# Reordering the work within each pipeline slot on the tensor and scalar engines, with the output stage moved one slot later

A Trainium2 kernel in raw Bass, reviewed for correctness before it was run.

## The reference

~~~python
import numpy as np
import jax
import jax.numpy as jnp
def _softmax(x, axis=-1):
    return jax.nn.softmax(x, axis=axis)
def _gelu(x):
    return jax.nn.gelu(x, approximate=True)
def _silu(x):
    return jax.nn.silu(x)
def _sigmoid(x):
    return jax.nn.sigmoid(x)
def _layernorm(x, axis=-1, eps=1e-5):
    m = jnp.mean(x, axis=axis, keepdims=True)
    v = jnp.var(x, axis=axis, keepdims=True)
    return (x - m) / jnp.sqrt(v + eps)
def _scatter_add(tgt, idx, src, axis=0):
    return tgt.at[idx].add(src)
def _segment_sum(src, seg, n):
    return jax.ops.segment_sum(src, seg, n)
kernel_name = 'mk_rec_standalone_d1_rec_e25b9a'
def setup_inputs(seed: int = 0):
    np.random.seed(seed)
    _w = jnp.asarray
    def _rec_inputs():
        import jax
        import jax.numpy as jnp
        _rk = jax.random.key(seed)
        r_X = jax.random.uniform(jax.random.fold_in(_rk, 1), (16384, 39), jnp.float32, 0.0, 9999)
        r_sparse_idx = jnp.stack([jax.random.randint(jax.random.fold_in(jax.random.fold_in(_rk, 2), 0), (16384,), 0, 10000, jnp.int32), jax.random.randint(jax.random.fold_in(jax.random.fold_in(_rk, 2), 1), (16384,), 0, 10000, jnp.int32), jax.random.randint(jax.random.fold_in(jax.random.fold_in(_rk, 2), 2), (16384,), 0, 10000, jnp.int32), jax.random.randint(jax.random.fold_in(jax.random.fold_in(_rk, 2), 3), (16384,), 0, 10000, jnp.int32), jax.random.randint(jax.random.fold_in(jax.random.fold_in(_rk, 2), 4), (16384,), 0, 10000, jnp.int32), jax.random.randint(jax.random.fold_in(jax.random.fold_in(_rk, 2), 5), (16384,), 0, 10000, jnp.int32), jax.random.randint(jax.random.fold_in(jax.random.fold_in(_rk, 2), 6), (16384,), 0, 10000, jnp.int32), jax.random.randint(jax.random.fold_in(jax.random.fold_in(_rk, 2), 7), (16384,), 0, 10000, jnp.int32), jax.random.randint(jax.random.fold_in(jax.random.fold_in(_rk, 2), 8), (16384,), 0, 10000, jnp.int32), jax.random.randint(jax.random.fold_in(jax.random.fold_in(_rk, 2), 9), (16384,), 0, 10000, jnp.int32), jax.random.randint(jax.random.fold_in(jax.random.fold_in(_rk, 2), 10), (16384,), 0, 10000, jnp.int32), jax.random.randint(jax.random.fold_in(jax.random.fold_in(_rk, 2), 11), (16384,), 0, 10000, jnp.int32), jax.random.randint(jax.random.fold_in(jax.random.fold_in(_rk, 2), 12), (16384,), 0, 10000, jnp.int32), jax.random.randint(jax.random.fold_in(jax.random.fold_in(_rk, 2), 13), (16384,), 0, 10000, jnp.int32), jax.random.randint(jax.random.fold_in(jax.random.fold_in(_rk, 2), 14), (16384,), 0, 10000, jnp.int32), jax.random.randint(jax.random.fold_in(jax.random.fold_in(_rk, 2), 15), (16384,), 0, 10000, jnp.int32), jax.random.randint(jax.random.fold_in(jax.random.fold_in(_rk, 2), 16), (16384,), 0, 10000, jnp.int32), jax.random.randint(jax.random.fold_in(jax.random.fold_in(_rk, 2), 17), (16384,), 0, 10000, jnp.int32), jax.random.randint(jax.random.fold_in(jax.random.fold_in(_rk, 2), 18), (16384,), 0, 10000, jnp.int32), jax.random.randint(jax.random.fold_in(jax.random.fold_in(_rk, 2), 19), (16384,), 0, 9999, jnp.int32), jax.random.randint(jax.random.fold_in(jax.random.fold_in(_rk, 2), 20), (16384,), 0, 10000, jnp.int32), jax.random.randint(jax.random.fold_in(jax.random.fold_in(_rk, 2), 21), (16384,), 0, 10000, jnp.int32), jax.random.randint(jax.random.fold_in(jax.random.fold_in(_rk, 2), 22), (16384,), 0, 10000, jnp.int32), jax.random.randint(jax.random.fold_in(jax.random.fold_in(_rk, 2), 23), (16384,), 0, 10000, jnp.int32), jax.random.randint(jax.random.fold_in(jax.random.fold_in(_rk, 2), 24), (16384,), 0, 10000, jnp.int32), jax.random.randint(jax.random.fold_in(jax.random.fold_in(_rk, 2), 25), (16384,), 0, 10000, jnp.int32)], axis=1)
        return r_X, r_sparse_idx
    r_X, r_sparse_idx = _rec_inputs()
    def _L0_rec_setup():
        import jax, jax.numpy as jnp
        import numpy as np
        B = 32768
        N_SPARSE = 26
        N_DENSE = 13
        VOCAB = 10000
        E = 64
        H = 2
        L = 3
        DH = E // H
        DNN_IN = N_DENSE + N_SPARSE * E
        H1, H2 = (256, 128)
        def _split_heads(x):
            b, f, _ = x.shape
            return jnp.moveaxis(x.reshape(b, f, H, DH), 2, 0)
        def _interacting_layer(att, wq, wk, wv, wres):
            q = _split_heads(jnp.einsum('bfe,eo->bfo', att, wq))
            k = _split_heads(jnp.einsum('bfe,eo->bfo', att, wk))
            v = _split_heads(jnp.einsum('bfe,eo->bfo', att, wv))
            scores = jnp.einsum('hbik,hbjk->hbij', q, k)
            attn = jax.nn.softmax(scores, axis=-1)
            out = jnp.einsum('hbij,hbjd->hbid', attn, v)
            b, f = (att.shape[0], att.shape[1])
            out = jnp.moveaxis(out, 0, 2).reshape(b, f, E)
            out = out + jnp.einsum('bfe,eo->bfo', att, wres)
            return jax.nn.relu(out)
        key = jax.random.key(seed)
        ks = jax.random.split(key, 12)
        sparse_idx = jax.random.randint(ks[0], (B, N_SPARSE), 0, VOCAB, dtype=jnp.int32)
        dense = jax.random.uniform(ks[1], (B, N_DENSE), dtype=jnp.float32)
        X = jnp.concatenate([sparse_idx.astype(jnp.float32), dense], axis=1)
        emb_tables = jax.random.normal(ks[2], (N_SPARSE, VOCAB, E), dtype=jnp.float32)
        Wq = jax.random.normal(ks[3], (L, E, E), dtype=jnp.float32) * 0.05
        Wk = jax.random.normal(ks[4], (L, E, E), dtype=jnp.float32) * 0.05
        Wv = jax.random.normal(ks[5], (L, E, E), dtype=jnp.float32) * 0.05
        Wres = jax.random.normal(ks[6], (L, E, E), dtype=jnp.float32) * 0.05
        dnn_W1 = jax.random.normal(ks[7], (DNN_IN, H1), dtype=jnp.float32) * 0.0001
        dnn_b1 = jnp.zeros((H1,), dtype=jnp.float32)
        dnn_W2 = jax.random.normal(ks[8], (H1, H2), dtype=jnp.float32) * 0.0001
        dnn_b2 = jnp.zeros((H2,), dtype=jnp.float32)
        out_W = jax.random.normal(ks[9], (N_SPARSE * E + H2, 1), dtype=jnp.float32) * 1e-05
        lin_W = jax.random.normal(ks[10], (N_SPARSE + N_DENSE, 1), dtype=jnp.float32) * 1e-05
        lin_b = jnp.zeros((1,), dtype=jnp.float32)
        return {'X': X, 'sparse_idx': sparse_idx, 'emb_tables': emb_tables, 'Wq': Wq, 'Wk': Wk, 'Wv': Wv, 'Wres': Wres, 'dnn_W1': dnn_W1, 'dnn_b1': dnn_b1, 'dnn_W2': dnn_W2, 'dnn_b2': dnn_b2, 'out_W': out_W, 'lin_W': lin_W, 'lin_b': lin_b}
    _L0_rec_all = _L0_rec_setup()
    _L0_rec_in = {k: v for k, v in _L0_rec_all.items() if k in ('emb_tables', 'Wq', 'Wk', 'Wv', 'Wres', 'dnn_W1', 'dnn_b1', 'dnn_W2', 'dnn_b2', 'out_W', 'lin_W', 'lin_b', )}
    del _L0_rec_all
    return {
        "r_X": r_X,
        "r_sparse_idx": r_sparse_idx,
        "L0_rec_emb_tables": _L0_rec_in["emb_tables"],
        "L0_rec_Wq": _L0_rec_in["Wq"],
        "L0_rec_Wk": _L0_rec_in["Wk"],
        "L0_rec_Wv": _L0_rec_in["Wv"],
        "L0_rec_Wres": _L0_rec_in["Wres"],
        "L0_rec_dnn_W1": _L0_rec_in["dnn_W1"],
        "L0_rec_dnn_b1": _L0_rec_in["dnn_b1"],
        "L0_rec_dnn_W2": _L0_rec_in["dnn_W2"],
        "L0_rec_dnn_b2": _L0_rec_in["dnn_b2"],
        "L0_rec_out_W": _L0_rec_in["out_W"],
        "L0_rec_lin_W": _L0_rec_in["lin_W"],
        "L0_rec_lin_b": _L0_rec_in["lin_b"],
    }
def reference(r_X, r_sparse_idx, L0_rec_emb_tables, L0_rec_Wq, L0_rec_Wk, L0_rec_Wv, L0_rec_Wres, L0_rec_dnn_W1, L0_rec_dnn_b1, L0_rec_dnn_W2, L0_rec_dnn_b2, L0_rec_out_W, L0_rec_lin_W, L0_rec_lin_b):
    import jax
    import jax.numpy as jnp
    def _L0_rec_ref(X, sparse_idx, emb_tables, Wq, Wk, Wv, Wres, dnn_W1, dnn_b1, dnn_W2, dnn_b2, out_W, lin_W, lin_b):
        import jax, jax.numpy as jnp
        import numpy as np
        B = 32768
        N_SPARSE = 26
        N_DENSE = 13
        VOCAB = 10000
        E = 64
        H = 2
        L = 3
        DH = E // H
        DNN_IN = N_DENSE + N_SPARSE * E
        H1, H2 = (256, 128)
        def _split_heads(x):
            b, f, _ = x.shape
            return jnp.moveaxis(x.reshape(b, f, H, DH), 2, 0)
        def _interacting_layer(att, wq, wk, wv, wres):
            q = _split_heads(jnp.einsum('bfe,eo->bfo', att, wq))
            k = _split_heads(jnp.einsum('bfe,eo->bfo', att, wk))
            v = _split_heads(jnp.einsum('bfe,eo->bfo', att, wv))
            scores = jnp.einsum('hbik,hbjk->hbij', q, k)
            attn = jax.nn.softmax(scores, axis=-1)
            out = jnp.einsum('hbij,hbjd->hbid', attn, v)
            b, f = (att.shape[0], att.shape[1])
            out = jnp.moveaxis(out, 0, 2).reshape(b, f, E)
            out = out + jnp.einsum('bfe,eo->bfo', att, wres)
            return jax.nn.relu(out)
        logit = jax.nn.relu(X @ lin_W + lin_b)
        emb = emb_tables[jnp.arange(N_SPARSE), sparse_idx]
        att = emb
        for l in range(L):
            att = _interacting_layer(att, Wq[l], Wk[l], Wv[l], Wres[l])
        att_flat = att.reshape(att.shape[0], -1)
        sparse_flat = emb.reshape(emb.shape[0], -1)
        dense_input = X[:, N_SPARSE:]
        dnn_in = jnp.concatenate([dense_input, sparse_flat], axis=1)
        h = jax.nn.relu(dnn_in @ dnn_W1 + dnn_b1)
        h = jax.nn.relu(h @ dnn_W2 + dnn_b2)
        stack = jnp.concatenate([att_flat, h], axis=-1)
        logit = logit + stack @ out_W
        return jax.nn.sigmoid(logit)
    y = _L0_rec_ref(r_X, r_sparse_idx, L0_rec_emb_tables, L0_rec_Wq, L0_rec_Wk, L0_rec_Wv, L0_rec_Wres, L0_rec_dnn_W1, L0_rec_dnn_b1, L0_rec_dnn_W2, L0_rec_dnn_b2, L0_rec_out_W, L0_rec_lin_W, L0_rec_lin_b)
    return y
_drawn_inputs = setup_inputs
def setup_inputs(seed=0):
    import zlib
    import numpy as np
    out = dict(_drawn_inputs(seed))
    spreads = {'L0_rec_dnn_b1': (0.0, 2.0), 'L0_rec_dnn_b2': (0.0, 2.0)}
    factors = {'r_X': 2.747,
     'L0_rec_emb_tables': 8.0,
     'L0_rec_Wq': 8.0,
     'L0_rec_Wk': 8.0,
     'L0_rec_Wv': 8.0,
     'L0_rec_Wres': 8.0,
     'L0_rec_dnn_W1': 200.0,
     'L0_rec_dnn_W2': 200.0,
     'L0_rec_out_W': 8.0,
     'L0_rec_lin_W': 2.719}
    for name, (base, spread) in spreads.items():
        noise = np.random.default_rng([zlib.crc32(name.encode()), seed]).standard_normal(out[name].shape)
        drawn = base * np.exp(spread * noise) if base else spread * noise
        out[name] = jnp.asarray(drawn.astype(out[name].dtype))
    for name, factor in factors.items():
        out[name] = (out[name] * factor).astype(out[name].dtype)
    return out
~~~

## The kernel before

This version passed the check below.

~~~python
import numpy as np
import concourse.bass as bass
from concourse import mybir
from contextlib import ExitStack
BATCH, FIELDS, DENSE, VOCAB, EMB = 16384, 26, 13, 10000, 64
HEADS, LAYERS, HIDDEN1, HIDDEN2 = 2, 3, 256, 128
FEATURES = FIELDS + DENSE
HD = EMB // HEADS
PE_ROWS = 128
FP = 32
PAIRS = 128
EXAMPLES = 2 * PAIRS
ITERATIONS = BATCH // EXAMPLES
CHUNK = 16
CHUNKS = PAIRS // CHUNK
QUADS = CHUNK // 4
BLOCKS = 4
COLS = CHUNK * FIELDS
QCOLS = 4 * FIELDS
UNITS = LAYERS * CHUNKS
PROJ, SCORE = 3, 2
TURN = CHUNKS - PROJ
VSLOTS = 4
TWINS = FIELDS // 2
PRODUCTS = 2 * (TWINS + 1)
DNN_SLOT, PER_SLOT = TURN, 4
H1_SLOT = DNN_SLOT + -(-PRODUCTS // PER_SLOT) - 1
L2_SLOT, X0_SLOT = H1_SLOT + 1, H1_SLOT + 2
FINAL_SLOT, SUM_SLOT, SIGMOID_SLOT = 1, 2, 3
def interacting_attention_recommender(nc, table, idx, offs, xt, wq, wk, wv, wr, w1, b1, w2, b2,
                                      ow_att, ow_dnn, lw, lb, out):
    fp32, i32 = mybir.dt.float32, mybir.dt.int32
    ALU = mybir.AluOpType
    ACT = mybir.ActivationFunctionType
    AX = mybir.AxisListType.X
    ctx = ExitStack()
    with ctx:
        def sb(name, shape, dt=fp32):
            return ctx.enter_context(nc.sbuf_tensor(name, shape, dt))
        def bank(name):
            return ctx.enter_context(nc.psum_tensor(name, [PE_ROWS, 512], fp32))
        def sem(name):
            return ctx.enter_context(nc.semaphore(name))
        w_att = sb("w_att", [PE_ROWS, LAYERS, 4, PE_ROWS])
        w1_emb = sb("w1_emb", [PE_ROWS, TWINS, HIDDEN1])
        w1_den = sb("w1_den", [DENSE, HIDDEN1])
        w2_sb = sb("w2_sb", [PE_ROWS, 2, HIDDEN2])
        b1_sb = sb("b1_sb", [PE_ROWS, 2])
        b2_sb = sb("b2_sb", [PE_ROWS, 1])
        ow_att_sb = sb("ow_att_sb", [PE_ROWS, FIELDS])
        ow_dnn_sb = sb("ow_dnn_sb", [PE_ROWS, 2, 2])
        lw_sb = sb("lw_sb", [FEATURES, 2, 2])
        lb_sb = sb("lb_sb", [2, 1])
        pick = sb("pick", [PE_ROWS, 2])
        ident = sb("ident", [PE_ROWS, PE_ROWS])
        idx_all = sb("idx_all", [QCOLS, ITERATIONS, PAIRS // 4 * 2], i32)
        offs_sb = sb("offs_sb", [QCOLS, 1], i32)
        idx_now = sb("idx_now", [QCOLS, PAIRS // 4 * 2], i32)
        rows = sb("rows", [QCOLS, PAIRS // 4, PE_ROWS])
        x0 = sb("x0", [PE_ROWS, CHUNKS, CHUNK, FP])
        x_dnn = sb("x_dnn", [PE_ROWS, TWINS, 2, CHUNKS, CHUNK])
        x = sb("x", [PE_ROWS, CHUNKS, CHUNK, FP])
        q_sb = [sb(f"q_sb{i}", [PE_ROWS, CHUNK, FP]) for i in range(2)]
        k_bd = [sb(f"k_bd{i}", [PE_ROWS, CHUNK, BLOCKS, FIELDS]) for i in range(2)]
        v_sb = [sb(f"v_sb{i}", [PE_ROWS, QUADS, PE_ROWS]) for i in range(VSLOTS)]
        e_sb = [sb(f"e_sb{i}", [PE_ROWS, QUADS * BLOCKS, FIELDS]) for i in range(2)]
        pt_sb = sb("pt_sb", [PE_ROWS, QUADS * BLOCKS, FP])
        p_sb = sb("p_sb", [PE_ROWS, QUADS * BLOCKS, FP])
        pt_bd = [sb(f"pt_bd{i}", [PE_ROWS, QUADS * BLOCKS, 4, FP]) for i in range(2)]
        row_max = sb("row_max", [PE_ROWS, QUADS * BLOCKS])
        row_sum = sb("row_sum", [PE_ROWS, QUADS * BLOCKS])
        row_inv = sb("row_inv", [PE_ROWS, QUADS * BLOCKS])
        weighed = sb("weighed", [PE_ROWS, CHUNK, FIELDS])
        att_part = sb("att_part", [PE_ROWS, PAIRS])
        x_den = sb("x_den", [DENSE, 2, PAIRS])
        x_all = sb("x_all", [FEATURES, 2, PAIRS])
        h1 = sb("h1", [PE_ROWS, 2, 2, PAIRS])
        h2 = sb("h2", [PE_ROWS, 2, PAIRS])
        lin = sb("lin", [2, PAIRS])
        logit = sb("logit", [2, PAIRS])
        expneg = sb("expneg", [2, PAIRS])
        denom = sb("denom", [2, PAIRS])
        result = sb("result", [2, PAIRS])
        q_ps, k_ps, v_ps, s_ps, o_ps, t_ps = (bank(n) for n in ("q_ps", "k_ps", "v_ps", "s_ps", "o_ps", "t_ps"))
        d_ps = [bank("d_ps0"), bank("d_ps1")]
        w_zeroed = sem("w_zeroed")
        buf_zeroed = sem("buf_zeroed")
        ident_ready = sem("ident_ready")
        att_w_loaded = sem("att_w_loaded")
        dnn_w_loaded = sem("dnn_w_loaded")
        idx_loaded = sem("idx_loaded")
        idx_ready = sem("idx_ready")
        gathered = [sem(f"gathered{c}") for c in range(CHUNKS)]
        x_den_loaded = sem("x_den_loaded")
        x_all_loaded = sem("x_all_loaded")
        xt_done = sem("xt_done")
        x0_ready = sem("x0_ready")
        q_done, k_done, v_done = sem("q_done"), sem("k_done"), sem("v_done")
        q_ready, k_ready, v_ready = sem("q_ready"), sem("k_ready"), sem("v_ready")
        s_done = sem("s_done")
        max_done, sub_done = sem("max_done"), sem("sub_done")
        exp_done = sem("exp_done")
        sum_done, inv_done, p_ready = sem("sum_done"), sem("inv_done"), sem("p_ready")
        pt_done = sem("pt_done")
        pt_ready = sem("pt_ready")
        o_done = sem("o_done")
        x_ready = sem("x_ready")
        weighed_done, att_done = sem("weighed_done"), sem("att_done")
        dnn_done = sem("dnn_done")
        h1_ready = sem("h1_ready")
        l2_done = sem("l2_done")
        h2_ready = sem("h2_ready")
        final_done = sem("final_done")
        lin_ready, logit_ready, expneg_ready = sem("lin_ready"), sem("logit_ready"), sem("expneg_ready")
        denom_ready, result_ready = sem("denom_ready"), sem("result_ready")
        stored = sem("stored")
        cleared, sp_cleared = sem("cleared"), sem("sp_cleared")
        def unit(it, s):
            n = it * UNITS + s
            return s % UNITS, n, not isinstance(n, int) or 0 <= n < ITERATIONS * UNITS
        def turn(it, s, back=0):
            i = it + (s // UNITS - back)
            return i, not isinstance(i, int) or 0 <= i < ITERATIONS
        def wait(eng, semaphore, value):
            if not isinstance(value, int) or value > 0:
                eng.wait_ge(semaphore, value)
        def over_slots(eng, slot):
            for s in range(-PROJ, TURN):
                slot(0, s)
            with eng.Fori(0, ITERATIONS - 1) as it:
                for s in range(TURN, TURN + UNITS):
                    slot(it, s)
            for s in range(TURN, TURN + UNITS):
                slot(ITERATIONS - 1, s)
        DNN_LOADS = 16 * 14
        block = ctx.enter_context(nc.Block())
        @block.sync
        def _(sp):
            sp.dma_start(idx_all[:, :, :], idx).then_inc(idx_loaded, 16)
            sp.dma_start(offs_sb[:, :], offs).then_inc(idx_loaded, 16)
            sp.wait_ge(w_zeroed, 3)
            for kind, w in enumerate((wq, wk, wv, wr)):
                for e in range(2):
                    half = slice(EMB * e, EMB * e + EMB)
                    sp.dma_start(w_att[half, :, kind, half], w.rearrange("l f o -> f l o")).then_inc(att_w_loaded, 16)
            for e in range(2):
                half = slice(EMB * e, EMB * e + EMB)
                sp.dma_start(w1_emb[half, :, :], w1[DENSE:, :].rearrange("(i t f) o -> t f i o", t=2, f=EMB)[e]).then_inc(dnn_w_loaded, 16)
                sp.dma_start(ow_att_sb[half, :], ow_att).then_inc(dnn_w_loaded, 16)
                sp.dma_start(ow_dnn_sb[:, e, e:e + 1], ow_dnn).then_inc(dnn_w_loaded, 16)
                sp.dma_start(lw_sb[:, e, e:e + 1], lw).then_inc(dnn_w_loaded, 16)
                sp.dma_start(lb_sb[e:e + 1, :], lb).then_inc(dnn_w_loaded, 16)
            sp.dma_start(w1_den[:, :], w1[0:DENSE, :]).then_inc(dnn_w_loaded, 16)
            sp.dma_start(x_den[:, :, :], xt[0, FIELDS:, :, :]).then_inc(x_den_loaded, 16)
            sp.dma_start(w2_sb[:, :, :], w2.rearrange("(k p) o -> p k o", p=PE_ROWS)).then_inc(dnn_w_loaded, 16)
            sp.dma_start(b1_sb[:, :], b1).then_inc(dnn_w_loaded, 16)
            sp.dma_start(b2_sb[:, :], b2).then_inc(dnn_w_loaded, 16)
            sp.dma_start(x_all[:, :, :], xt[0]).then_inc(x_all_loaded, 16)
            def store(it):
                sp.wait_ge(result_ready, it + 1)
                sp.sem_inc(sp_cleared, 1)
                sp.dma_start(out[it], result[:, :]).then_inc(stored, 16)
            with sp.Fori(0, ITERATIONS - 1) as it:
                sp.wait_ge(dnn_done, it + 1)
                sp.sem_inc(sp_cleared, 1)
                sp.dma_start(x_den[:, :, :], xt[it + 1, FIELDS:, :, :]).then_inc(x_den_loaded, 16)
                sp.wait_ge(final_done, it + 1)
                sp.sem_inc(sp_cleared, 1)
                sp.dma_start(x_all[:, :, :], xt[it + 1]).then_inc(x_all_loaded, 16)
                store(it)
            store(ITERATIONS - 1)
            sp.wait_ge(stored, 16 * ITERATIONS)
        @block.gpsimd
        def _(pool):
            pool.memset(w_att[:, :, :, :], 0.0).then_inc(w_zeroed, 1)
            pool.memset(ow_dnn_sb[:, :, :], 0.0).then_inc(w_zeroed, 1)
            pool.memset(lw_sb[:, :, :], 0.0).then_inc(w_zeroed, 1)
            pool.memset(ident[:, :], 0.0).then_inc(ident_ready, 1)
            pool.wait_ge(ident_ready, 1)
            pool.affine_select(out=ident[:, :], in_=ident[:, :], compare_op=ALU.not_equal, fill=1.0,
                               base=0, pattern=[[-1, PE_ROWS]], channel_multiplier=1).then_inc(ident_ready, 1)
            pool.wait_ge(idx_loaded, 32)
            def gather(it, first):
                if not first:
                    for c in range(CHUNKS):
                        pool.wait_ge(gathered[c], it * (16 * 2 * QUADS))
                pool.tensor_tensor(idx_now[:, :], idx_all[:, it, :], offs_sb[:, :].to_broadcast([QCOLS, PAIRS // 4 * 2]),
                                   ALU.add).then_inc(idx_ready, 1)
                pool.wait_ge(idx_ready, it + 1)
                pool.sem_inc(cleared, 1)
                for c in range(CHUNKS):
                    if not first:
                        pool.wait_ge(xt_done, it * CHUNKS + (c + 1 - CHUNKS))
                    pool.sem_inc(cleared, 1)
                    for g in range(c * QUADS, (c + 1) * QUADS):
                        for e in range(2):
                            pool.indirect_dma_start(
                                out=rows[:, g, EMB * e:EMB * e + EMB], out_offset=None, in_=table,
                                in_offset=bass.IndirectOffsetOnAxis(ap=idx_now[:, 2 * g + e:2 * g + e + 1], axis=0),
                            ).then_inc(gathered[c], 16)
            gather(0, True)
            with pool.Fori(1, ITERATIONS) as it:
                gather(it, False)
        @block.tensor
        def _(pe):
            def embed(it, c):
                wait(pe, gathered[c], (it + 1) * (16 * 2 * QUADS))
                wait(pe, x0_ready, it * CHUNKS + c)
                for g in range(QUADS):
                    last = pe.transpose(t_ps[:, g * QCOLS:(g + 1) * QCOLS], rows[:, c * QUADS + g, :], ident[0:QCOLS, 0:QCOLS])
                last.then_inc(xt_done, 1)
            pe.wait_ge(ident_ready, 2)
            pe.wait_ge(att_w_loaded, 16 * 8)
            def slot(it, s):
                if s < TURN:
                    embed(0, s + PROJ)
                u, n, there = unit(it, s + PROJ)
                if there:
                    l, c = divmod(u, CHUNKS)
                    src = x if l else x0
                    if l:
                        wait(pe, x_ready, n + (1 - CHUNKS))
                    else:
                        wait(pe, x0_ready, turn(it, s + PROJ)[0] * CHUNKS + (c + 1))
                    cols = src[:, c, :, 0:FIELDS]
                    wait(pe, q_ready, n)
                    pe.matmul(q_ps[:, 0:COLS], w_att[:, l, 0, :], cols, start=True, stop=True).then_inc(q_done, 1)
                    wait(pe, k_ready, n)
                    pe.matmul(k_ps[:, 0:COLS], w_att[:, l, 1, :], cols, start=True, stop=True).then_inc(k_done, 1)
                    wait(pe, v_ready, n)
                    for g in range(QUADS):
                        last = pe.matmul(v_ps[:, g * PE_ROWS:(g + 1) * PE_ROWS], src[:, c, 4 * g:4 * g + 4, :],
                                         w_att[:, l, 2, :], start=True, stop=True)
                    last.then_inc(v_done, 1)
                u, n, there = unit(it, s + SCORE)
                if there:
                    wait(pe, q_ready, n + 1)
                    wait(pe, k_ready, n + 1)
                    wait(pe, sub_done, n)
                    for p in range(CHUNK):
                        g, a = divmod(p, 4)
                        last = pe.matmul(s_ps[FP * a:FP * a + FP, g * QCOLS:(g + 1) * QCOLS], q_sb[u % 2][:, p, :],
                                         k_bd[u % 2][:, p, :, :], start=True, stop=True)
                    last.then_inc(s_done, 1)
                u, n, there = unit(it, s)
                if there:
                    l, c = divmod(u, CHUNKS)
                    src = x if l else x0
                    wait(pe, x_ready, n)
                    pe.matmul(o_ps[:, 0:COLS], w_att[:, l, 3, :], src[:, c, :, 0:FIELDS], start=True, stop=False,
                              skip_group_check=True)
                    wait(pe, v_ready, n + 1)
                    wait(pe, pt_ready, n + 1)
                    for g in range(QUADS):
                        for b in range(BLOCKS):
                            last = pe.matmul(o_ps[FP * b:FP * b + FP, g * QCOLS:(g + 1) * QCOLS],
                                             v_sb[u % VSLOTS][:, g, HD * b:HD * b + HD],
                                             pt_bd[u % 2][:, g * BLOCKS + b, :, 0:FIELDS], start=False, stop=True,
                                             skip_group_check=True)
                    last.then_inc(o_done, 1)
                i, there = turn(it, s)
                if there and DNN_SLOT <= u <= H1_SLOT:
                    if u == DNN_SLOT:
                        pe.wait_ge(dnn_w_loaded, DNN_LOADS)
                        wait(pe, h1_ready, i)
                        wait(pe, x0_ready, i * CHUNKS + CHUNKS)
                        wait(pe, x_den_loaded, (i + 1) * 16)
                    done = (u - DNN_SLOT) * PER_SLOT
                    for product in range(done, min(done + PER_SLOT, PRODUCTS)):
                        half, t = divmod(product, TWINS + 1)
                        hidden = slice(half * PE_ROWS, (half + 1) * PE_ROWS)
                        if t < TWINS:
                            last = pe.matmul(d_ps[half][:, 0:EXAMPLES], w1_emb[:, t, hidden],
                                             x_dnn[:, t, :, :, :].rearrange("p e c n -> p (e c n)"), start=t == 0, stop=False)
                        else:
                            last = pe.matmul(d_ps[half][:, 0:EXAMPLES], w1_den[:, hidden],
                                             x_den[:, :, :].rearrange("p e n -> p (e n)"), start=False, stop=True)
                    if u == H1_SLOT:
                        last.then_inc(dnn_done, 1)
                if there and u == L2_SLOT:
                    wait(pe, h1_ready, i + 1)
                    wait(pe, logit_ready, i)
                    for k in range(2):
                        last = pe.matmul(t_ps[:, 0:EXAMPLES], w2_sb[:, k, :], h1[:, k, :, :], start=k == 0, stop=k == 1)
                    last.then_inc(l2_done, 1)
                i, there = turn(it, s, back=-1)
                if there and X0_SLOT <= u < X0_SLOT + CHUNKS:
                    if u == X0_SLOT:
                        wait(pe, h2_ready, i)
                    embed(i, u - X0_SLOT)
                i, there = turn(it, s, back=1)
                if there and u == FINAL_SLOT:
                    wait(pe, x_all_loaded, (i + 1) * 16)
                    wait(pe, att_done, (i + 1) * CHUNKS)
                    wait(pe, h2_ready, i + 1)
                    if not isinstance(i, int) or i + 1 < ITERATIONS:
                        wait(pe, x0_ready, i * CHUNKS + 2 * CHUNKS)
                    pe.matmul(t_ps[0:2, PAIRS:2 * PAIRS], pick[:, :], att_part[:, :], start=True, stop=False)
                    for e in range(2):
                        pe.matmul(t_ps[0:2, PAIRS:2 * PAIRS], ow_dnn_sb[:, e, :], h2[:, e, :], start=False, stop=e == 1)
                    for e in range(2):
                        last = pe.matmul(t_ps[0:2, 0:PAIRS], lw_sb[:, e, :], x_all[:, e, :], start=e == 0, stop=e == 1)
                    last.then_inc(final_done, 1)
            over_slots(pe, slot)
        @block.scalar
        def _(act):
            def embed(it, c):
                wait(act, xt_done, it * CHUNKS + (c + 1))
                twins = t_ps[:, 0:COLS].rearrange("p (n i t) -> p t i n", t=2, i=TWINS)
                for e in range(2):
                    for t in range(2):
                        act.activation(x_dnn[EMB * t:EMB * t + EMB, :, e, c, :], twins[EMB * e:EMB * e + EMB, t, :, :], ACT.Copy)
                act.activation(x0[:, c, :, 0:FIELDS], t_ps[:, 0:COLS].rearrange("p (n f) -> p n f", f=FIELDS),
                               ACT.Copy).then_inc(x0_ready, 1)
            act.wait_ge(buf_zeroed, 5)
            def slot(it, s):
                if s < TURN:
                    embed(0, s + PROJ)
                u, n, there = unit(it, s + PROJ)
                if there:
                    wait(act, q_done, n + 1)
                    wait(act, s_done, n - 1)
                    act.activation(q_sb[u % 2][:, :, 0:FIELDS], q_ps[:, 0:COLS].rearrange("p (n f) -> p n f", f=FIELDS),
                                   ACT.Copy).then_inc(q_ready, 1)
                    wait(act, k_done, n + 1)
                    for b in range(BLOCKS):
                        part = slice(FP * b, FP * b + FP)
                        last = act.activation(k_bd[u % 2][part, :, b, :],
                                              k_ps[part, 0:COLS].rearrange("p (n f) -> p n f", f=FIELDS), ACT.Copy)
                    last.then_inc(k_ready, 1)
                    wait(act, v_done, n + 1)
                    wait(act, o_done, n + (1 - VSLOTS))
                    act.activation(v_sb[u % VSLOTS][:, :, :].rearrange("p g n -> p (g n)"), v_ps[:, :], ACT.Copy).then_inc(v_ready, 1)
                u, n, there = unit(it, s + SCORE)
                if there:
                    wait(act, sub_done, n + 1)
                    act.activation(e_sb[u % 2][:, :, :], e_sb[u % 2][:, :, :], ACT.Exp).then_inc(exp_done, 1)
                u, n, there = unit(it, s)
                if there:
                    c = u % CHUNKS
                    act.wait_ge(buf_zeroed, 10)
                    wait(act, o_done, n + 1)
                    if u < CHUNKS:
                        wait(act, att_done, turn(it, s)[0] * CHUNKS)
                    act.activation(x[:, c, :, 0:FIELDS], o_ps[:, 0:COLS].rearrange("p (n f) -> p n f", f=FIELDS),
                                   ACT.Relu).then_inc(x_ready, 1)
                i, there = turn(it, s)
                if there and u == H1_SLOT:
                    wait(act, dnn_done, i + 1)
                    act.wait_ge(dnn_w_loaded, DNN_LOADS)
                    for half in range(2):
                        last = act.activation(h1[:, half, :, :].rearrange("p e n -> p (e n)"), d_ps[half][:, 0:EXAMPLES],
                                              ACT.Relu, bias=b1_sb[:, half:half + 1])
                    last.then_inc(h1_ready, 1)
                if there and u == L2_SLOT:
                    wait(act, l2_done, i + 1)
                    act.activation(h2[:, :, :].rearrange("p e n -> p (e n)"), t_ps[:, 0:EXAMPLES], ACT.Relu,
                                   bias=b2_sb[:, 0:1]).then_inc(h2_ready, 1)
                i, there = turn(it, s, back=-1)
                if there and X0_SLOT <= u < X0_SLOT + CHUNKS:
                    embed(i, u - X0_SLOT)
                i, there = turn(it, s, back=1)
                if there and u == FINAL_SLOT:
                    wait(act, final_done, i + 1)
                    act.activation(lin[:, :], t_ps[0:2, 0:PAIRS], ACT.Relu, bias=lb_sb[:, 0:1]).then_inc(lin_ready, 1)
                if there and u == SUM_SLOT:
                    wait(act, logit_ready, i + 1)
                    act.activation(expneg[:, :], logit[:, :], ACT.Exp, scale=-1.0).then_inc(expneg_ready, 1)
            over_slots(act, slot)
        @block.vector
        def _(dve):
            dve.memset(x0[:, :, :, :], 0.0).then_inc(buf_zeroed, 1)
            for t in q_sb:
                dve.memset(t[:, :, :], 0.0).then_inc(buf_zeroed, 1)
            for t in k_bd:
                dve.memset(t[:, :, :, :], 0.0).then_inc(buf_zeroed, 1)
            dve.memset(x[:, :, :, :], 0.0).then_inc(buf_zeroed, 1)
            dve.memset(p_sb[:, :, :], 0.0).then_inc(buf_zeroed, 1)
            for t in pt_bd:
                dve.memset(t[:, :, :, :], 0.0).then_inc(buf_zeroed, 1)
            dve.memset(pick[:, :], 0.0).then_inc(buf_zeroed, 1)
            dve.wait_ge(buf_zeroed, 10)
            for e in range(2):
                dve.memset(pick[EMB * e:EMB * e + EMB, e:e + 1], 1.0).then_inc(buf_zeroed, 1)
            def spread(u, a):
                part = slice(FP * a, FP * a + FP)
                return dve.tensor_copy(pt_bd[u % 2][part, :, a, 0:FIELDS], pt_sb[part, :, 0:FIELDS])
            def slot(it, s):
                u1, n1, there1 = unit(it, s + SCORE)
                u2, n2, there2 = unit(it, s + SCORE - 1)
                wide = [PE_ROWS, QUADS * BLOCKS, FIELDS]
                scores = s_ps[:, 0:COLS].rearrange("p (m k) -> p m k", k=FIELDS)
                if there1:
                    wait(dve, s_done, n1 + 1)
                    dve.tensor_reduce(row_max[:, :], scores, AX, ALU.max).then_inc(max_done, 1)
                if there2:
                    wait(dve, p_ready, n2 + 1)
                    dve.transpose(pt_sb[:, :, :], p_sb[:, :, :]).then_inc(pt_done, 1)
                if there1:
                    wait(dve, max_done, n1 + 1)
                    dve.tensor_tensor(e_sb[u1 % 2][:, :, :], scores, row_max[:, :].unsqueeze(2).to_broadcast(wide),
                                      ALU.subtract).then_inc(sub_done, 1)
                if there2:
                    wait(dve, pt_done, n2 + 1)
                    wait(dve, o_done, n2 - 1)
                    for a in range(4):
                        last = spread(u2, a)
                    last.then_inc(pt_ready, 1)
                if there1:
                    e = e_sb[u1 % 2]
                    wait(dve, exp_done, n1 + 1)
                    dve.tensor_reduce(row_sum[:, :], e[:, :, :], AX, ALU.add).then_inc(sum_done, 1)
                    wait(dve, sum_done, n1 + 1)
                    dve.reciprocal(row_inv[:, :], row_sum[:, :]).then_inc(inv_done, 1)
                    wait(dve, inv_done, n1 + 1)
                    wait(dve, pt_ready, n1)
                    dve.tensor_tensor(p_sb[:, :, 0:FIELDS], e[:, :, :], row_inv[:, :].unsqueeze(2).to_broadcast(wide),
                                      ALU.mult).then_inc(p_ready, 1)
                u, n, there = unit(it, s - 1)
                if there and u >= (LAYERS - 1) * CHUNKS:
                    c = u % CHUNKS
                    count = turn(it, s - 1)[0] * CHUNKS + (c + 1)
                    wait(dve, x_ready, n + 1)
                    dve.wait_ge(dnn_w_loaded, DNN_LOADS)
                    wait(dve, att_done, count - 1)
                    dve.tensor_tensor(weighed[:, :, :], x[:, c, :, 0:FIELDS],
                                      ow_att_sb[:, :].unsqueeze(1).to_broadcast([PE_ROWS, CHUNK, FIELDS]),
                                      ALU.mult).then_inc(weighed_done, 1)
                    wait(dve, weighed_done, count)
                    if c == 0:
                        wait(dve, final_done, turn(it, s - 1)[0])
                    dve.tensor_reduce(att_part[:, c * CHUNK:(c + 1) * CHUNK], weighed[:, :, :], AX, ALU.add).then_inc(att_done, 1)
                i, there = turn(it, s, back=1)
                if there and s % UNITS == SUM_SLOT:
                    wait(dve, lin_ready, i + 1)
                    dve.tensor_tensor(logit[:, :], t_ps[0:2, PAIRS:2 * PAIRS], lin[:, :], ALU.add).then_inc(logit_ready, 1)
                if there and s % UNITS == SIGMOID_SLOT:
                    wait(dve, expneg_ready, i + 1)
                    dve.tensor_scalar(denom[:, :], expneg[:, :], 1.0, None, ALU.add).then_inc(denom_ready, 1)
                    wait(dve, denom_ready, i + 1)
                    wait(dve, stored, i * 16)
                    dve.reciprocal(result[:, :], denom[:, :]).then_inc(result_ready, 1)
            over_slots(dve, slot)
_NAMES = ["table", "idx", "offs", "xt", "wq", "wk", "wv", "wr", "w1", "b1", "w2", "b2", "ow_att", "ow_dnn", "lw", "lb"]
def kernel(**inputs):
    import concourse.bacc as _bacc
    from concourse.bass_utils import run_bass_kernel_spmd as _run
    g = {k.replace("L0_rec_", ""): np.asarray(v) for k, v in inputs.items()}
    idx = g["r_sparse_idx"].reshape(ITERATIONS, 2, PAIRS // 4, 4, FIELDS)
    att = FIELDS * EMB
    laid = {
        "table": g["emb_tables"].reshape(FIELDS * VOCAB, EMB),
        "idx": idx.transpose(3, 4, 0, 2, 1).reshape(QCOLS, ITERATIONS, PAIRS // 4 * 2),
        "offs": np.tile(np.arange(FIELDS, dtype=np.int32) * VOCAB, 4).reshape(QCOLS, 1),
        "xt": g["r_X"].reshape(ITERATIONS, 2, PAIRS, FEATURES).transpose(0, 3, 1, 2),
        "wq": g["Wq"], "wk": g["Wk"], "wv": g["Wv"], "wr": g["Wres"],
        "w1": g["dnn_W1"], "b1": g["dnn_b1"].reshape(2, PE_ROWS).T,
        "w2": g["dnn_W2"], "b2": g["dnn_b2"].reshape(HIDDEN2, 1),
        "ow_att": g["out_W"][:att].reshape(FIELDS, EMB).T, "ow_dnn": g["out_W"][att:],
        "lw": g["lin_W"], "lb": g["lin_b"].reshape(1, 1),
    }
    nc = _bacc.Bacc("TRN2", target_bir_lowering=False, num_devices=1)
    arrays, args = {}, []
    for name in _NAMES:
        a = np.ascontiguousarray(laid[name])
        arrays[f"in_{name}"] = a
        args.append(nc.dram_tensor(f"in_{name}", a.shape, mybir.dt.from_np(a.dtype), kind="ExternalInput").ap())
    out = nc.dram_tensor("out", (ITERATIONS, 2, PAIRS), mybir.dt.float32, kind="ExternalOutput").ap()
    interacting_attention_recommender(nc, *args, out)
    r = _run(nc, [arrays], core_ids=[0])
    return np.asarray(r.results[0]["out"]).reshape(BATCH, 1)
~~~

## The change

The change regroups each slot of the software pipeline so that work whose inputs are ready early is issued first. On the tensor engine the residual product, the DNN products, the embedding transposes and the final products now precede the score and attention-output products. On the scalar engine the softmax exponential moves to the end of the slot, behind the Relu evacuation and the DNN and output steps. The final, sum and sigmoid steps each move one slot later to leave time for the last attention partial sums.

~~~diff
--- before.py
+++ after.py
@@ -25,9 +25,9 @@
 PRODUCTS = 2 * (TWINS + 1)
 DNN_SLOT, PER_SLOT = TURN, 4
 H1_SLOT = DNN_SLOT + -(-PRODUCTS // PER_SLOT) - 1
 L2_SLOT, X0_SLOT = H1_SLOT + 1, H1_SLOT + 2
-FINAL_SLOT, SUM_SLOT, SIGMOID_SLOT = 1, 2, 3
+FINAL_SLOT, SUM_SLOT, SIGMOID_SLOT = 2, 3, 4
 def interacting_attention_recommender(nc, table, idx, offs, xt, wq, wk, wv, wr, w1, b1, w2, b2,
                                       ow_att, ow_dnn, lw, lb, out):
     fp32, i32 = mybir.dt.float32, mybir.dt.int32
     ALU = mybir.AluOpType
@@ -231,34 +231,16 @@
                     for g in range(QUADS):
                         last = pe.matmul(v_ps[:, g * PE_ROWS:(g + 1) * PE_ROWS], src[:, c, 4 * g:4 * g + 4, :],
                                          w_att[:, l, 2, :], start=True, stop=True)
                     last.then_inc(v_done, 1)
-                u, n, there = unit(it, s + SCORE)
-                if there:
-                    wait(pe, q_ready, n + 1)
-                    wait(pe, k_ready, n + 1)
-                    wait(pe, sub_done, n)
-                    for p in range(CHUNK):
-                        g, a = divmod(p, 4)
-                        last = pe.matmul(s_ps[FP * a:FP * a + FP, g * QCOLS:(g + 1) * QCOLS], q_sb[u % 2][:, p, :],
-                                         k_bd[u % 2][:, p, :, :], start=True, stop=True)
-                    last.then_inc(s_done, 1)
                 u, n, there = unit(it, s)
                 if there:
                     l, c = divmod(u, CHUNKS)
                     src = x if l else x0
                     wait(pe, x_ready, n)
                     pe.matmul(o_ps[:, 0:COLS], w_att[:, l, 3, :], src[:, c, :, 0:FIELDS], start=True, stop=False,
                               skip_group_check=True)
-                    wait(pe, v_ready, n + 1)
-                    wait(pe, pt_ready, n + 1)
-                    for g in range(QUADS):
-                        for b in range(BLOCKS):
-                            last = pe.matmul(o_ps[FP * b:FP * b + FP, g * QCOLS:(g + 1) * QCOLS],
-                                             v_sb[u % VSLOTS][:, g, HD * b:HD * b + HD],
-                                             pt_bd[u % 2][:, g * BLOCKS + b, :, 0:FIELDS], start=False, stop=True,
-                                             skip_group_check=True)
-                    last.then_inc(o_done, 1)
+                u = s % UNITS
                 i, there = turn(it, s)
                 if there and DNN_SLOT <= u <= H1_SLOT:
                     if u == DNN_SLOT:
                         pe.wait_ge(dnn_w_loaded, DNN_LOADS)
@@ -300,8 +282,29 @@
                         pe.matmul(t_ps[0:2, PAIRS:2 * PAIRS], ow_dnn_sb[:, e, :], h2[:, e, :], start=False, stop=e == 1)
                     for e in range(2):
                         last = pe.matmul(t_ps[0:2, 0:PAIRS], lw_sb[:, e, :], x_all[:, e, :], start=e == 0, stop=e == 1)
                     last.then_inc(final_done, 1)
+                u, n, there = unit(it, s + SCORE)
+                if there:
+                    wait(pe, q_ready, n + 1)
+                    wait(pe, k_ready, n + 1)
+                    wait(pe, sub_done, n)
+                    for p in range(CHUNK):
+                        g, a = divmod(p, 4)
+                        last = pe.matmul(s_ps[FP * a:FP * a + FP, g * QCOLS:(g + 1) * QCOLS], q_sb[u % 2][:, p, :],
+                                         k_bd[u % 2][:, p, :, :], start=True, stop=True)
+                    last.then_inc(s_done, 1)
+                u, n, there = unit(it, s)
+                if there:
+                    wait(pe, v_ready, n + 1)
+                    wait(pe, pt_ready, n + 1)
+                    for g in range(QUADS):
+                        for b in range(BLOCKS):
+                            last = pe.matmul(o_ps[FP * b:FP * b + FP, g * QCOLS:(g + 1) * QCOLS],
+                                             v_sb[u % VSLOTS][:, g, HD * b:HD * b + HD],
+                                             pt_bd[u % 2][:, g * BLOCKS + b, :, 0:FIELDS], start=False, stop=True,
+                                             skip_group_check=True)
+                    last.then_inc(o_done, 1)
             over_slots(pe, slot)
         @block.scalar
         def _(act):
             def embed(it, c):
@@ -330,12 +333,8 @@
                     last.then_inc(k_ready, 1)
                     wait(act, v_done, n + 1)
                     wait(act, o_done, n + (1 - VSLOTS))
                     act.activation(v_sb[u % VSLOTS][:, :, :].rearrange("p g n -> p (g n)"), v_ps[:, :], ACT.Copy).then_inc(v_ready, 1)
-                u, n, there = unit(it, s + SCORE)
-                if there:
-                    wait(act, sub_done, n + 1)
-                    act.activation(e_sb[u % 2][:, :, :], e_sb[u % 2][:, :, :], ACT.Exp).then_inc(exp_done, 1)
                 u, n, there = unit(it, s)
                 if there:
                     c = u % CHUNKS
                     act.wait_ge(buf_zeroed, 10)
@@ -365,8 +364,12 @@
                     act.activation(lin[:, :], t_ps[0:2, 0:PAIRS], ACT.Relu, bias=lb_sb[:, 0:1]).then_inc(lin_ready, 1)
                 if there and u == SUM_SLOT:
                     wait(act, logit_ready, i + 1)
                     act.activation(expneg[:, :], logit[:, :], ACT.Exp, scale=-1.0).then_inc(expneg_ready, 1)
+                u, n, there = unit(it, s + SCORE)
+                if there:
+                    wait(act, sub_done, n + 1)
+                    act.activation(e_sb[u % 2][:, :, :], e_sb[u % 2][:, :, :], ACT.Exp).then_inc(exp_done, 1)
             over_slots(act, slot)
         @block.vector
         def _(dve):
             dve.memset(x0[:, :, :, :], 0.0).then_inc(buf_zeroed, 1)
~~~

## The check

The check is the build for the chip, then a run in the instruction-level simulator with its race detector on. The run must end, and the outputs must be finite and agree with the reference within bounds. The ways it can end:

A. it passes
B. a data race: two accesses to the same memory (SBUF, PSUM or DRAM) that nothing orders, a PSUM bank conflict among them
C. a semaphore race: a wait that different increments can meet, or an increment or clear that is not ordered with a wait and can change what the wait sees
D. deadlock or hang: instructions wait on each other for ever, whether the build finds the cycle, the simulator stops, or the run times out
E. NaN or inf turns up in an output or on the way
F. wrong values: finite, but they differ from the reference by more than the check allows
G. a read of memory that was never written or still holds another tile's data, or an access out of bounds
H. the build refuses the kernel: no space, an operand or instruction that the hardware rules do not allow, or a check of the builder such as low-precision accumulation
I. the chip stops the program with an error

## The review, before the run

Constants: `CHUNKS` 8, `UNITS` 24, `PROJ` 3, `SCORE` 2, `TURN` 5, `ITERATIONS` 64. The loop runs slots 5 to 28. FINAL, SUM and SIGMOID fall at slots 26, 27 and 28, and 28 is still inside `range(TURN, TURN + UNITS)`.

**Least trusted place: the scalar engine's exponential, now last in its slot.** Each engine issues in program order, so every wait ahead of the Exp must be met without `exp_done` of that same unit. The vector engine's lines are unchanged; only its sum and sigmoid steps move one slot later with the constants. In slot s it waits `wait(dve, exp_done, n1 + 1)` for unit s+2, and only after that does it weigh unit s-1 and form the logit.

Slot 24, trip `it = 0`:
- The scalar engine has u = 0 and reaches the Relu of unit 24. It runs `wait(act, att_done, turn(it, s)[0] * CHUNKS)`. `turn(0, 24)` gives 1, so it needs `att_done >= 8`.
- The eighth `att_done` belongs to unit 23. The vector engine weighs unit s-1, so this also happens in its slot 24. `count` there is 0*8 + 7 + 1 = 8.
- Before that weighing, the vector engine waits for `exp_done` of n1 = 26, so it needs 27.
- The scalar engine has issued exponentials for units 0 to 25 by the end of slot 23, so `exp_done` is 26. The Exp of unit 26 sits in slot 24 behind the Relu.

The scalar engine holds `exp_done` at 26 while waiting for `att_done` 8. The vector engine holds `att_done` at 7 while waiting for `exp_done` 27. No other engine increments either semaphore. In the old order Exp came before the Relu, so the vector engine could pass and weigh unit 23.

The tensor engine finishes slot 24. In slot 25 it stops at `wait(pe, x_ready, n)` with n = 25, since unit 24's Relu never runs. The sync engine waits on `final_done`, and gpsimd on later transposes. Nothing moves again.

A second cycle of the same kind stands at slot 27. The scalar engine waits for `logit_ready` before its Exp, while the vector engine waits for that Exp before the logit. Shifting FINAL, SUM and SIGMOID together keeps ACT's `expneg` and DVE's logit in one slot, so it does not help.

**Other places checked**
- Tensor order in a slot: the residual product waits for `x_ready` of unit s-1, and scores wait for `sub_done` of unit s+1. Attention output waits for `pt_ready` of unit s, raised in vector slot s-1. All come from earlier slots.
- `o_ps`: the residual product starts the group, other banks are written in between, and the group is then extended. No other product clears that bank's written bits, and the Relu still waits for `o_done`. Safe.
- `s_ps`: rewritten only after `sub_done` of the previous unit. Safe.
- `q_sb` and `k_bd`: rewritten after `s_done` n-1, which covers the reader two units back. `v_sb` has four slots, guarded by `o_done`. Safe.
- `e_sb`: Exp still waits for `sub_done` n+1. Reuse two units later follows the vector engine's own `p_ready` wait. Safe.
- `t_ps`: layer 2 waits for `logit_ready`, transposes for `h2_ready` and `x0_ready`, and the final products for `x0_ready` of the next turn. The later slots stay clear of slots 12 to 20. Safe.
- H1, L2 and embed on the scalar engine depend on tensor work now issued before the scores, so they close no cycle.
- Shapes, dtypes, DMA counts and arithmetic are unchanged, and so are the zero fills, so no new build refusal, unwritten read or numeric change appears.

A race ahead of slot 24 seems unlikely, because every guard in slots -3 to 23 is retained.

A 2%, B 1%, C 1%, D 94%, E 0%, F 1%, G 0%, H 1%, I 0%.

Forecast: D.

## The result

The version deadlocked.

~~~text
DeadlockException: Deadlock detected!
simulate(): machine quiescent with 13 timeline(s) still parked — deadlock:
  core 0 I-2105: parked on DeviceAcquire { device: Engine { engine: PE, component: WAIT_STAGE }, role: OTHER, parts: DeviceParts { mask: 65535, mode: 0 } }
  core 0 I-2105: parked on SemWait { wait: SyncWait { sync_type: semaphore, id: 135, ant_name: Some("x_ready"), wait_mode: sem_ge_reg, wait_value: None, wait_reg: Some("PE_tmp_1940") }, receive_overhead_ns: 29 }
  core 0 I-2108: parked on DeviceAcquire { device: Engine { engine: PE, component: WAIT_STAGE }, role: OTHER, parts: DeviceParts { mask: 65535, mode: 0 } }
  core 0 I-358: parked on SemWait { wait: SyncWait { sync_type: semaphore, id: 117, ant_name: Some("xt_done"), wait_mode: sem_ge_reg, wait_value: None, wait_reg: Some("Pool_tmp_355") }, receive_overhead_ns: 8 }
  core 0 I-3832: parked on SemWait { wait: SyncWait { sync_type: semaphore, id: 137, ant_name: Some("att_done"), wait_mode: sem_ge_reg, wait_value: None, wait_reg: Some("Activation_tmp_3568") }, receive_overhead_ns: 8 }
  core 0 I-3834: parked on DeviceAcquire { device: Engine { engine: Activation, component: WAIT_STAGE }, role: OTHER, parts: DeviceParts { mask: 65535, mode: 0 } }
  core 0 I-3836: parked on DeviceAcquire { device: Engine { engine: Activation, component: WAIT_STAGE }, role: OTHER, parts: DeviceParts { mask: 65535, mode: 0 } }
  core 0 I-4820: parked on SemWait { wait: SyncWait { sync_type: semaphore, id: 128, ant_name: Some("exp_done"), wait_mode: sem_ge_reg, wait_value: None, wait_reg: Some("DVE_tmp_4805") }, receive_overhead_ns: 7 }
  core 0 I-4822: parked on DeviceAcquire { device: Engine { engine: DVE, component: WAIT_STAGE }, role: OTHER, parts: DeviceParts { mask: 65535, mode: 0 } }
  core 0 I-4824: parked on DeviceAcquire { device: Engine { engine: DVE, component: WAIT_STAGE }, role: OTHER, parts: DeviceParts { mask: 65535, mode: 0 } }
  core 0 I-96: parked on SemWait { wait: SyncWait { sync_type: semaphore, id: 142, ant_name: Some("final_done"), wait_mode: sem_ge_reg, wait_value: None, wait_reg: Some("SP_tmp_84") }, receive_overhead_ns: 0 }
  Core 0: ACT waits for DVE, DVE waits for ACT.
  The program has branches, so an instruction said to be still to come may never run.
  Core 0: ACT is stuck at I-3832 (Activation, kernel.py:344): att_done (Sem137) is 7 and must be >= 8. DVE I-4630 (TensorReduce, kernel.py:435) adds 1 on each pass of its loop, and DVE is stuck in that loop at I-4820; 15 more instructions would add to it.
[cut]
~~~

## The repair

A later version passed the same check. Against the failing version:

~~~diff
--- before.py
+++ after.py
@@ -164,10 +164,10 @@
                 sp.wait_ge(dnn_done, it + 1)
                 sp.sem_inc(sp_cleared, 1)
                 sp.dma_start(x_den[:, :, :], xt[it + 1, FIELDS:, :, :]).then_inc(x_den_loaded, 16)
-                sp.wait_ge(final_done, it + 1)
+                store(it)
+                sp.wait_ge(stored, (it + 1) * 16)
                 sp.sem_inc(sp_cleared, 1)
                 sp.dma_start(x_all[:, :, :], xt[it + 1]).then_inc(x_all_loaded, 16)
-                store(it)
             store(ITERATIONS - 1)
             sp.wait_ge(stored, 16 * ITERATIONS)
         @block.gpsimd
@@ -244,7 +244,6 @@
                 if there and DNN_SLOT <= u <= H1_SLOT:
                     if u == DNN_SLOT:
                         pe.wait_ge(dnn_w_loaded, DNN_LOADS)
-                        wait(pe, h1_ready, i)
                         wait(pe, x0_ready, i * CHUNKS + CHUNKS)
                         wait(pe, x_den_loaded, (i + 1) * 16)
                     done = (u - DNN_SLOT) * PER_SLOT
@@ -261,7 +260,6 @@
                         last.then_inc(dnn_done, 1)
                 if there and u == L2_SLOT:
                     wait(pe, h1_ready, i + 1)
-                    wait(pe, logit_ready, i)
                     for k in range(2):
                         last = pe.matmul(t_ps[:, 0:EXAMPLES], w2_sb[:, k, :], h1[:, k, :, :], start=k == 0, stop=k == 1)
                     last.then_inc(l2_done, 1)
@@ -339,8 +337,6 @@
                     c = u % CHUNKS
                     act.wait_ge(buf_zeroed, 10)
                     wait(act, o_done, n + 1)
-                    if u < CHUNKS:
-                        wait(act, att_done, turn(it, s)[0] * CHUNKS)
                     act.activation(x[:, c, :, 0:FIELDS], o_ps[:, 0:COLS].rearrange("p (n f) -> p n f", f=FIELDS),
                                    ACT.Relu).then_inc(x_ready, 1)
                 i, there = turn(it, s)
@@ -362,13 +358,14 @@
                 if there and u == FINAL_SLOT:
                     wait(act, final_done, i + 1)
                     act.activation(lin[:, :], t_ps[0:2, 0:PAIRS], ACT.Relu, bias=lb_sb[:, 0:1]).then_inc(lin_ready, 1)
-                if there and u == SUM_SLOT:
+                u, n, there = unit(it, s + SCORE)
+                if there:
+                    wait(act, sub_done, n + 1)
+                    act.activation(e_sb[u % 2][:, :, :], e_sb[u % 2][:, :, :], ACT.Exp).then_inc(exp_done, 1)
+                i, there = turn(it, s, back=1)
+                if there and s % UNITS == SUM_SLOT:
                     wait(act, logit_ready, i + 1)
                     act.activation(expneg[:, :], logit[:, :], ACT.Exp, scale=-1.0).then_inc(expneg_ready, 1)
-                u, n, there = unit(it, s + SCORE)
-                if there:
-                    wait(act, sub_done, n + 1)
-                    act.activation(e_sb[u % 2][:, :, :], e_sb[u % 2][:, :, :], ACT.Exp).then_inc(exp_done, 1)
             over_slots(act, slot)
         @block.vector
         def _(dve):
@@ -425,13 +422,12 @@
                     count = turn(it, s - 1)[0] * CHUNKS + (c + 1)
                     wait(dve, x_ready, n + 1)
                     dve.wait_ge(dnn_w_loaded, DNN_LOADS)
-                    wait(dve, att_done, count - 1)
+                    if c > 0:
+                        wait(dve, att_done, count - 1)
                     dve.tensor_tensor(weighed[:, :, :], x[:, c, :, 0:FIELDS],
                                       ow_att_sb[:, :].unsqueeze(1).to_broadcast([PE_ROWS, CHUNK, FIELDS]),
                                       ALU.mult).then_inc(weighed_done, 1)
                     wait(dve, weighed_done, count)
-                    if c == 0:
-                        wait(dve, final_done, turn(it, s - 1)[0])
                     dve.tensor_reduce(att_part[:, c * CHUNK:(c + 1) * CHUNK], weighed[:, :, :], AX, ALU.add).then_inc(att_done, 1)
                 i, there = turn(it, s, back=1)
                 if there and s % UNITS == SUM_SLOT:
@@ -441,7 +437,6 @@
                     wait(dve, expneg_ready, i + 1)
                     dve.tensor_scalar(denom[:, :], expneg[:, :], 1.0, None, ALU.add).then_inc(denom_ready, 1)
                     wait(dve, denom_ready, i + 1)
-                    wait(dve, stored, i * 16)
                     dve.reciprocal(result[:, :], denom[:, :]).then_inc(result_ready, 1)
             over_slots(dve, slot)
 _NAMES = ["table", "idx", "offs", "xt", "wq", "wk", "wv", "wr", "w1", "b1", "w2", "b2", "ow_att", "ow_dnn", "lw", "lb"]
~~~

## Which parts matter

Each of these was run through the same check:

- the repair without its part at lines 247 to 264 (from `wait(pe, h1_ready, i)`) of the failing version: passed the check
- the repair without its part at lines 428 to 428 (from `wait(dve, att_done, count - 1)`) of the failing version: passed the check
- the repair without its part at lines 433 to 444 (from `if c == 0:`) of the failing version: passed the check
- the repair without its part at lines 167 to 170 (from `sp.wait_ge(final_done, it + 1)`) of the failing version: failed with a data race ("RaceCondition: Single-core race (core 0) / WRITE(result) without proper synchronization with prior op READ(result) that updates stored to 16, but this WRITE only waited on stored >= 0. The prior op is SDMA packets on HWDGE queue of SP (qSPDynamicHW) engines 0,1 (#28 on engine 0). / Prior Instruction I-106 :  SP DMACopy out=[dt.float32@out_set:R[SP_tmp_104][[128, 2], [1, 128]], R64[SP_bcreg1_lo:SP_bcreg1_hi]] in=[dt.float32@result_set:[[128, 2], [1, 128]], R64[SP_bcreg1_lo:SP_bcreg1_hi]] queue=qSPDynamicHW mode=Copy oob_is_err=True cce_op=AluOpType.bypass")
- only the part of the repair at lines 167 to 170 (from `sp.wait_ge(final_done, it + 1)`) of the failing version: deadlocked, as before
- only the part of the repair at lines 247 to 264 (from `wait(pe, h1_ready, i)`) of the failing version: deadlocked, as before

## Why

**The fault.** The change moved the softmax exponential from before the Relu to the end of the scalar engine's slot. The Relu has a wait in front of it that the vector engine can meet only after it has seen that same exponential.

Code order in one slot s:

- Scalar engine: copies for unit s+3, then `wait(act, att_done, turn(it, s)[0] * CHUNKS)` and the Relu of unit s, then the DNN and output steps. Last come the Exp of unit s+2 and its `exp_done`.
- Vector engine: maximum, transpose, subtract and spread, then `wait(dve, exp_done, n1 + 1)` for unit s+2. After that come the weighing of unit s-1 and its `att_done`.

Count it out at s = 24 with `it` = 0. The Relu is for u = 0, so `u < CHUNKS` holds. `turn` gives 1, so the wait asks for `att_done` >= 8.

Slots 17 to 23 weighed units 16 to 22, which makes 7. The eighth increment belongs to unit 23, weighed in the vector engine's slot 24 behind its wait for `exp_done` 27. The scalar engine has issued the Exp of units 0 to 25 by the end of slot 23, so `exp_done` is 26. The 27th stands behind the blocked Relu.

The tool reports the same: `att_done (Sem137) is 7 and must be >= 8` at the Relu, and the vector engine parked on `exp_done`. The tensor engine on `x_ready`, sync on `final_done` and gpsimd on `xt_done` are followers. In the old order the Exp came before the Relu, so `exp_done` 27 did not depend on the eighth weighing.

A second cycle of the same shape stands in the text at slot 27. The scalar engine waits for `logit_ready` ahead of its Exp, and the vector engine forms the logit after waiting for that Exp. No run reached it.

**What removes it.** Two scalar-engine edits break these two cycles.

- Deleting the `att_done` wait ahead of the Relu opens the first.
- Moving the Exp ahead of the `logit_ready` wait opens the second. The test there becomes `s % UNITS == SUM_SLOT` because `u` now names unit s+2.

The deletion is a cure and gives up no protection. The Relu of unit 24+c overwrites chunk c of `x`, last read by the weighing of unit 16+c in slot 17+c. That Relu waits for `o_done`, which needs `pt_ready` from the spread in the vector engine's slot 23+c. Between the two, the vector engine has waited for `weighed_done` of that reading. The repaired version passed with the race detector on.

**What has nothing to do with it.** The repair was run without the `h1_ready`/`logit_ready` removals on the tensor engine, without the `c > 0` guard, and without the removal of the vector engine's `final_done` and `stored` waits. Each run passed, so no single one of the three is needed.

The sync-engine part alone still deadlocked, and so did the tensor-engine part alone. Leaving the sync part out gave a race on `result`, because the repair also drops `wait(dve, stored, i * 16)`. The new order carries that guarantee instead: the store completes, then `x_all` is loaded, and the next final product waits for that load. This part pays for another edit of the repair.

The repair keeps the tensor engine's new order and `FINAL_SLOT, SUM_SLOT, SIGMOID_SLOT = 2, 3, 4`, so neither of these alone causes the deadlock.

**Not settled.** The two scalar-engine edits were never run by themselves, nor either without the other. That they suffice with every other line left as it was follows from the code; not run. Putting the Exp back ahead of the Relu should also open both cycles; not run.

## On a chip

The chip would hang as well: the Trainium skill's page "Debugging Trainium Hangs" names an unsatisfiable set of semaphore waits as a cause of kernel hangs, and its page "PSUM — Partial Sum Buffer" describes the ScalarE and VectorE queues as strict FIFO, so neither engine can go round its blocked instruction. No run on a chip is shown.

## The review in hindsight

The review was right in both the letter and the cause. The deciding step was to write out slot 24 for both engines in code order: "The scalar engine holds `exp_done` at 26 while waiting for `att_done` 8. The vector engine holds `att_done` at 7 while waiting for `exp_done` 27."

The tool later printed the same 7 and 8. It also showed the tensor, sync and gpsimd engines parked on the semaphores that the review had predicted or implied.

The review also named the `logit_ready` cycle at slot 27. No run reached that one, but the repair moves the Exp ahead of that wait. Its finding that the tensor engine's reorder was safe fits the repaired version, which keeps that order and passed. No real flaw shows.

## What to carry to other kernels

When an instruction moves later in an engine's program, list every wait it now stands behind. For each, ask whether the engine that meets it, or one that it depends on in turn, first waits for the moved instruction. Do the count at the slot where a conditional wait first asks for more than zero, which here was the first slot of the next turn. A wait that asks for a whole turn's count when only one older chunk matters can close such a cycle, so check whether another chain already orders the reuse. When a wait is dropped, name the chain that replaces it: leaving out the sync-engine reorder here brought a race on `result`.
